# A change to a kernel

A Trainium2 kernel in raw Bass. Each change is traced through the code before it is run; then its result is given, and at the end why.

## The inputs

The reference program's inputs, by name, type and shape:

~~~text
x: float32 [4, 128, 128, 128]
L0_conv_ln_w: float32 [128]
L0_conv_ln_b: float32 [128]
L0_conv_W_in: float32 [512, 128]
L0_conv_conv_w: float32 [256, 4]
L0_conv_conv_b: float32 [256]
L0_conv_W_xproj: float32 [40, 256]
L0_conv_W_dt: float32 [256, 8]
L0_conv_b_dt: float32 [256]
L0_conv_A_log: float32 [256, 16]
L0_conv_D: float32 [256]
L0_conv_W_out: float32 [128, 256]
L1_conv_sw1: float32 [64, 128]
L1_conv_sb1: float32 [64]
L1_conv_sw2: float32 [32, 64]
L1_conv_sb2: float32 [32]
L1_conv_sw3: float32 [16, 32]
L1_conv_sb3: float32 [16]
L1_conv_mw1: float32 [32, 17]
L1_conv_mb1: float32 [32]
L1_conv_mw2: float32 [32, 32]
L1_conv_mb2: float32 [32]
L1_conv_mw3: float32 [16, 32]
L1_conv_mb3: float32 [16]
L1_conv_mw4: float32 [1, 16]
L1_conv_mb4: float32 [1]
~~~

## The kernel

This version passes the check below. Parts that the changes do not touch are left out, as marked.

~~~python
from contextlib import ExitStack
import concourse.bass as bass
from concourse import mybir
F32 = mybir.dt.float32
BF16 = mybir.dt.bfloat16
ALU = mybir.AluOpType
ACT = mybir.ActivationFunctionType
P = 128
L = 512
NS = 16
TAPS = 4
# ... lines 12 to 17 stand in the diff
SLOPE = 0.01
SIGMOID_ZERO = -44.0
EPS = 1e-5
def mamba_sdf_kernel(nc, x, w_in_t, conv_w_t, conv_b, ln_w, ln_b, w_xproj_t, w_dt_t, b_dt, a_log,
                     d_skip, w_out_t, sw1_t, sb1, sw2_t, sb2, sw3, sb3, mw1_t, mw1_pt, mb1, mw2_bd, mb2,
                     mw3_bd, mb3, mw4_bd, mb4, center, group_mean, ones_mean, ident, pick, points, out):
    B, _, N = x.shape
    T = N // L
    PAIRS = T // 2
    with ExitStack() as ctx:
        def sb(name, shape, dt=F32):
            return ctx.enter_context(nc.sbuf_tensor(name, shape, dt))
# ... lines 30 to 68 left out
        X = sb("X", [P, N])
        stats = sb("stats", [P, T, 6])
        mv = sb("mv", [P, 2])
        dev = sb("dev", [P, 1])
        vd = sb("vd", [P, 1])
        lnv = sb("lnv", [P, 1])
        gr = sb("gr", [P, 1])
        gs = sb("gs", [P, 1])
        cen_r = sb("cen_r", [P, P])
        cs = sb("cs", [P, 1])
        s1r = sb("s1r", [P, 64])
        b1r = sb("b1r", [64, 1])
        arena = sb("arena", [P, 56 * L])
        def over(k, n):
            return arena[:, k * L:(k + n) * L]
        def halves(k):
            return over(k, 2).rearrange("p (h l) -> p h l", h=2)
        H = over(0, 2 * HR).rearrange("p (n h l) -> p n h l", n=HR, h=2)
        ch = [halves(16 + 2 * i) for i in range(CR)]
        csb = [over(24 + i, 1) for i in range(CR)]
        dbu = [halves(28 + 2 * i) for i in range(2)]
        dA = [halves(32 + 2 * i) for i in range(2)]
        delta = [halves(36 + 2 * i) for i in range(2)]
        du = [halves(40 + 2 * i) for i in range(2)]
        u = [halves(44 + 2 * i) for i in range(2)]
        sz = [halves(48 + 2 * i) for i in range(2)]
        yo = halves(52)
        exz = halves(54)
        carried = sb("carried", [P, NS, 2])
        bc = [sb(f"bc{i}", [96, L], BF16) for i in range(2)]
        ln = sb("ln", [P, L])
        dts = ln
        xnf = sb("xnf", [P, TAPS - 1 + L])
        ex = sb("ex", [P, 2, L])
        mid = ex[64:96, 0, 0:L // 2].bitcast(BF16)
        w_x = csb[0][:, 0:2 * P]
        tapw = over(16, 2).rearrange("p (k n) -> p k n", n=2 * P)
        t1 = [over(4 * i, 4).rearrange("p (k l) -> p k l", k=GQ) for i in range(4)]
        t2 = [over(16 + 4 * i, 4).rearrange("p (k l) -> p k l", k=GQ) for i in range(4)]
        t3 = [over(32 + 2 * i, 2).rearrange("p (k l) -> p k l", k=2) for i in range(4)]
# ... lines 109 to 114 left out
        ps = ctx.enter_context(nc.psum_tensor("ps", [P, 8, L], F32))
# ... lines 116 to 133 left out
        s_cv, s_kc, s_ec, s_lc, s_rc, s_u = sem("s_conv"), sem("s_limited_c"), sem("s_exp_c"), sem("s_log_c"), sem("s_sigmoid_c"), sem("s_u")
        s_xd, s_hi, s_dts, s_rest, s_mid, s_lo = sem("s_xdbl"), sem("s_bc_high"), sem("s_dt_copied"), sem("s_bc_rest"), sem("s_bc_mid"), sem("s_bc_low")
        s_dt, s_ab, s_rl, s_ed, s_sp, s_del, s_du = sem("s_dt"), sem("s_abs_dt"), sem("s_relu_dt"), sem("s_exp_dt"), sem("s_log_dt"), sem("s_delta"), sem("s_delta_u")
        s_B, s_C, s_mulb, s_dA0, s_dA1 = sem("s_B_spread"), sem("s_C_spread"), sem("s_dBu"), sem("s_decay0"), sem("s_decay1")
        s_dA = [s_dA0, s_dA1]
        s_scan = [sem("s_scan0"), sem("s_scan1")]
        s_Ccp, s_ch, s_sum = sem("s_C_copied"), sem("s_Ch"), sem("s_summed")
        s_yv, s_gate, s_o, s_res, s_st1 = sem("s_y_out"), sem("s_gated"), sem("s_projected"), sem("s_residual"), sem("s_stats1")
# ... lines 142 to 155 left out
        dve_counts = {s_xn: 1, s_car: 1, s_xnf: 1, s_kz: 1, s_last: NS // 4, s_kc: 1, s_rest: 1, s_mid: 2, s_lo: 1,
                      s_del: 1, s_du: 1, s_mulb: NS, s_scan[0]: NS, s_scan[1]: NS, s_yv: 1, s_res: 1, s_st1: 1,
                      s_f1l: 1, s_f2l: 1, s_l1: NG, s_l2: NG, s_lim: 1, s_ob: 1}
        def chunk_zero(eng, counts):
            for s, n in counts.items():
                eng.sem_inc(s, n)
# ... lines 162 to 165 left out
            (pk[:], pick), (s1[:], sw1_t), (bs1[:], sb1), (s2[:], sw2_t), (bs2[:], sb2), (s3[:], sw3), (bs3[:], sb3),
            (m1[:], mw1_t), (m1p[:], mw1_pt), (bm1[:], mb1), (m2[:], mw2_bd), (bm2[:], mb2), (m3[:], mw3_bd),
            (bm3[:], mb3), (m4[:], mw4_bd), (bm4[:], mb4), (pts[:], points),
        ]
        W_ALL = 16 * len(loads)
        XPARTS = 8
        def fresh(eng, value):
            return eng.snap(eng.to_reg(value))
        def plain(eng):
# ... lines 175 to 188 stand in the diff
            chunk_zero(sp, {s_out[0]: 16, s_out[1]: 16})
            for dst, src in loads:
                sp.dma_start(dst, src).then_inc(s_w, 16)
            with sp.Fori(0, B) as b:
                sp.wait_ge(s_ob, b * T + 1)
# ... lines 194 to 200 stand in the diff
            for par in range(2):
                sp.wait_ge(s_out[par], 16 * (B * PAIRS + 1))
        @block.tensor
        def _(pe):
            mm = nc.tensor.matmul
            chunk_zero(pe, pe_counts)
            pe.wait_ge(s_w, W_ALL)
            mm(ps[0:32, 0, 0:P], s3[:, :], m1[:, :], start=True, stop=True).then_inc(s_pe0, 1)
            mm(ps[:, 1, 0:1], m1[:, :], bs3[:, :], start=True, stop=True).then_inc(s_pe0, 1)
# ... lines 210 to 216 left out
            def prep(t, col):
                def center_it():
                    pe.wait_ge(s_rl, t)
                    mm(pp[:, 0, :], cen_r[:, :], X[:, bass.ds(col, L)], start=True, stop=True).then_inc(s_cen, 1)
                def variance():
                    pe.wait_ge(s_sq, t + 1)
                    mm(pp[:, 1, :], omean[:, :].to_broadcast([P, P]), ln[:, :], start=True, stop=True).then_inc(s_var, 1)
                def z(h, start=False):
                    pe.wait_ge(s_xnf, t + 1)
                    if not start:
                        pe.wait_ge(s_res, t - 1)
                    pe.wait_ge(s_zc, t * 2 + h)
                    mm(qp, w_z[:, h * P:(h + 1) * P], xnf[:, TAPS - 1:], start=True, stop=True).then_inc(s_z, 1)
                def conv(h, a):
                    if h == 0 and a == 0:
                        pe.wait_ge(s_xnf, t + 1)
                        pe.wait_ge(s_lv, t + 1)
                    for k in range(a, a + 2):
                        m = mm(pp[:, h, :], w_conv[:, k, h, :], xnf[:, k:k + L], start=k == 0, stop=k == TAPS - 1)
                    if a == 2:
                        m.then_inc(s_cv, 1)
                def xdbl():
                    pe.wait_ge(s_u, t + 1)
                    for h in range(2):
                        m = mm(pp[0:104, 0, :], w_xp[:, h, :], u_of(t)[:, h, :], start=h == 0, stop=h == 1)
                    m.then_inc(s_xd, 1)
                def step_size():
                    pe.wait_ge(s_dts, t + 1)
                    pe.wait_ge(s_rest, t + 1)
                    for h in range(2):
                        m = mm(pp[:, h, :], w_dt[96:104, h, :], dts[96:104, :], start=True, stop=True)
                    m.then_inc(s_dt, 1)
                return center_it, variance, z, conv, xdbl, step_size
# ... lines 250 to 252 left out
            def spread_b(t, n, par):
                if n == 0:
                    pe.wait_ge(s_lo, t + 1)
                pe.wait_ge(s_mulb, t * NS + (n - 1))
# ... lines 257 to 260 left out
            def add_state(t, n):
                if n == 0:
                    pe.wait_ge(s_yv, t)
                pe.wait_ge(s_ch, t * NS + (n + 1))
                for h in range(2):
                    m = mm(y_ps[:, h, :], idn[:, :], ch[n % CR][:, h, :], start=n == 0, stop=n == NS - 1)
                m.then_inc(s_sum, 1)
            def project_out(t, z_ahead):
                pe.wait_ge(s_gate, t + 1)
                pe.wait_ge(s_zc, t * 2 + (4 if z_ahead else 2))
# ... lines 271 to 315 stand in the diff
                cen_()
                var_()
                for h in range(2):
                    for a in (0, 2):
                        conv_(h, a)
                z_(0, True)
                xd_()
                z_(1, True)
                dt_()
# ... lines 325 to 330 stand in the diff
                project_out(t, False)
            def features(t, col, par):
                def first_layer():
                    pe.wait_ge(s_g, t)
                    mm(f_ps[0:64], s1r[:, :], X[:, bass.ds(col, L)], start=True, stop=True).then_inc(s_f1, 1)
                def second_layer():
                    pe.wait_ge(s_f1l, t + 1)
                    plain(pe)
                    mm(f_ps[0:32], s2[:, :], f1, start=True, stop=True).then_inc(s_f2, 1)
                def third_layer():
                    pe.wait_ge(s_f2l, t + 1)
# ... lines 342 to 355 left out
                    for e in range(2):
                        m = mm(m3_ps[64 * e:64 * e + 64, s, :], m3[:, :], t2[k % 4][:, 2 * s + e, :],
                               start=True, stop=True)
                m.then_inc(s_m3, 1)
            def mm4(t, k):
                pe.wait_ge(s_l3, t * NG + (k + 1))
                if k == 1:
                    pe.wait_ge(s_lim, t)
                for quadrant in range(4):
# ... lines 365 to 371 stand in the diff
                    if k >= 2:
                        mm3(t, k - 2)
                    elif not first:
                        mm3(t - 1, NG - 2 + k)
                    if k in (5, 7):
# ... lines 377 to 383 stand in the diff
                            f_b()
                        if k == 4:
                            f_c()
            with pe.Fori(0, B) as b:
                t0 = fresh(pe, b * T + 1)
                pe.wait_ge(s_w, W_ALL)
                group_norm(b * 2, cen[:, :], P)
                pe.wait_ge(s_nb, b * 2 + 1)
                layer0_start(t0)
                walk(pe, b, layer0)
                layer0_end(fresh(pe, b * T + T))
# ... lines 395 to 397 left out
                for f in features(fresh(pe, b * T + 1), 0, 0):
                    f()
                walk(pe, b, layer1)
                t9 = fresh(pe, b * T + T)
# ... lines 402 to 406 left out
        def _(act):
# ... lines 408 to 417 left out
            def prep(t, start=False):
# ... lines 419 to 432 left out
                    act.wait_ge(exp, t + 1)
                    A(v, v, ACT.Ln, bias=1.0).then_inc(log, 1)
                def sigmoid_of(v, log, done):
                    act.wait_ge(log, t + 1)
                    A(v, v, ACT.Exp, scale=-1.0).then_inc(done, 1)
                def copy_z(par, h):
                    act.wait_ge(s_z, t * 2 + (h + 1))
                    if not start:
                        act.wait_ge(s_gate, t - 1)
                    A(sz[par][:, h, :], qp, ACT.Copy).then_inc(s_zc, 1)
                def copy_conv(par, h):
                    act.wait_ge(s_cv, t * 2 + (h + 1))
                    A(u[par][:, h, :], pp[:, h, :], ACT.Identity, bias=cb[:, h:h + 1]).then_inc(s_cc, 1)
                def sigmoid_z(step):
                    if step == 0:
                        exp_of(exz, s_kz, s_ez)
                    if step == 1:
                        log_of(exz, s_ez, s_lz)
                    if step == 2:
                        sigmoid_of(exz, s_lz, s_rz)
                def sigmoid_c(step):
                    if step == 0:
                        exp_of(ex[:, :, :], s_kc, s_ec)
                    if step == 1:
# ... lines 457 to 464 left out
                def linear_parts(par):
# ... lines 466 to 471 left out
                    if not start:
                        act.wait_ge(s_du, t - 1)
                    for h in range(2):
                        m = A(delta[par][:, h, :], pp[:, h, :], ACT.Relu, bias=bdt[:, h:h + 1])
# ... lines 476 to 480 left out
                    A(ex[:, :, :], ex[:, :, :], ACT.Ln, bias=1.0).then_inc(s_sp, 1)
                return square, rstd, copy_conv, sigmoid_c, copy_z, sigmoid_z, parts, linear_parts, softplus
            def decay(t, n, par):
                if n == 0:
                    act.wait_ge(s_del, t + 1)
                for h in range(2):
                    act.wait_ge(s_scan[h], t * NS + (n - 1))
                    A(dA[n % 2][:, h, :], delta[par][:, h, :], ACT.Exp, scale=a_neg[:, h, n:n + 1]).then_inc(s_dA[h], 1)
            def copy_c(t, n):
# ... lines 490 to 513 stand in the diff
                            ez_({10: 0, 11: 1, 14: 2}[n])
                        if n == 11:
                            parts_(1 - par)
                        if n == 12:
# ... lines 518 to 523 stand in the diff
                    act.wait_ge(s_f2, t)
                    A(f1, f_ps[0:64], ACT.Identity, bias=b1r[:, :]).then_inc(s_f1a, 1)
                def second_layer():
                    act.wait_ge(s_f2, t + 1)
                    act.wait_ge(s_gp, t)
                    A(f2, f_ps[0:32], ACT.Identity, bias=bs2[:, :]).then_inc(s_f2a, 1)
                def third_layer():
                    act.wait_ge(s_gp, t + 1)
                    A(g[par], f_ps, ACT.Copy).then_inc(s_g, 1)
                return first_layer, second_layer, third_layer
# ... lines 534 to 546 left out
                act.wait_ge(s_m3, t * NG + (k + 1))
                act.wait_ge(s_m4, t * (NG // 2) + (k // 2 - 1))
                act.wait_ge(s_l3, t * NG + (k - 1))
                A(t3[k % 4], m3_ps, ACT.Relu, bias=bm3s[:, 1:2], scale=1 - SLOPE)
                A(t3s[k % 2], m3_ps, ACT.Identity, bias=bm3s[:, 0:1], scale=SLOPE).then_inc(s_t3, 1)
            def sdf(t):
                act.wait_ge(s_lim, t + 1)
                A(sg, sg, ACT.Exp, scale=-1.0).then_inc(s_e, 1)
                act.wait_ge(s_e, t + 1)
# ... lines 556 to 567 stand in the diff
                    if k >= 2:
                        bias3(t, k - 2)
                    elif not first:
# ... lines 571 to 577 stand in the diff
                            f_b()
                        if k == 4:
                            f_c()
            act.wait_ge(s_dve0, 1)
            with act.Fori(0, B) as b:
                t0 = fresh(act, b * T + 1)
                group_norm(b * 2)
                act.wait_ge(s_nb, b * 2 + 1)
                sq_, rs_, cc_, ec_, zc_, ez_, parts_, lp_, sp_ = prep(t0, True)
                sq_()
                rs_()
                for h in range(2):
                    cc_(0, h)
                for step in range(3):
                    ec_(step)
                for h in range(2):
                    zc_(0, h)
                parts_(0)
                lp_(0)
                sp_()
                for step in range(3):
# ... lines 599 to 604 stand in the diff
                t1st = fresh(act, b * T + 1)
                for f in features(t1st, 0):
                    f()
                for k in range(2):
                    bias1(t1st, k, 0)
                walk(act, b, layer1)
                t9 = fresh(act, b * T + T)
                bias3(t9, NG - 2)
                bias3(t9, NG - 1)
                sdf(t9)
        @block.gpsimd
        def _(pool):
            chunk_zero(pool, pool_counts)
            def gate(t, par):
                pool.wait_ge(s_yv, t + 1)
                pool.wait_ge(s_sz, t + 1)
                nc.gpsimd.tensor_tensor(yo, yo, sz[par], ALU.mult).then_inc(s_gate, 1)
            def times_c(t, n):
                pool.wait_ge(s_Ccp, t * NS + (n + 1))
                pool.wait_ge(s_scan[0], t * NS + (n + 1))
                pool.wait_ge(s_scan[1], t * NS + (n + 1))
                pool.wait_ge(s_sum, t * NS + (n + 1 - CR))
                c = csb[n % CR].rearrange("p (o l) -> p o l", o=1).to_broadcast([P, 2, L])
                nc.gpsimd.tensor_tensor(ch[n % CR], H[:, n % HR, :, :], c, ALU.mult).then_inc(s_ch, 1)
            def silu_c(t, par):
                pool.wait_ge(s_rc, t + 1)
                nc.gpsimd.tensor_tensor(u[par], u[par], ex[:, :, :], ALU.mult).then_inc(s_u, 1)
# ... lines 632 to 643 stand in the diff
            def bias1_last(t, k, par):
                if k == 0:
                    pool.wait_ge(s_g, t + 1)
                pool.wait_ge(s_m2, t * (2 * NG) + 2 * (k - 3))
                q = GQ * k + GQ - 2
                features = g[par].rearrange("p (o l) -> p o l", o=1).to_broadcast([P, 2, L])
                quads = ptb[:, q:q + 2].rearrange("p (q o) -> p q o", o=1).to_broadcast([P, 2, L])
                nc.gpsimd.tensor_tensor(t1[k % 4][:, GQ - 2:, :], features, quads, ALU.add).then_inc(s_t1p, 1)
# ... lines 652 to 662 stand in the diff
                    elif not first:
                        leaky3(t - 1, NG - 2 + k)
            with pool.Fori(0, B) as b:
                t0 = fresh(pool, b * T + 1)
                silu_c(t0, 0)
                silu_z(t0, 0)
                walk(pool, b, layer0)
                gate(b * T + T, 1)
                t1st = fresh(pool, b * T + 1)
                bias1_last(t1st, 0, 0)
                bias1_last(t1st, 1, 0)
                walk(pool, b, layer1)
                t9 = fresh(pool, b * T + T)
# ... lines 676 to 678 left out
        def _(dve):
            V = nc.vector
            chunk_zero(dve, dve_counts)
            dve.wait_ge(s_w, W_ALL)
            V.memset(epsc[:, :], EPS).then_inc(s_dve0, 1)
            win = w_x.rearrange("p (o n) -> p o n", o=1).to_broadcast([P, TAPS, 2 * P])
            V.tensor_tensor(w_conv[:, :, :, :].rearrange("p k h n -> p k (h n)"), tapw, win, ALU.mult).then_inc(s_dve0, 1)
            dve.wait_ge(s_act0, 1)
            V.tensor_scalar(a_neg[:, :, :], a_neg[:, :, :], -1.0, None, ALU.mult).then_inc(s_dve0, 1)
            dve.wait_ge(s_pe0, 2)
            V.tensor_copy(gw[:, :], ps[0:32, 0, 0:P]).then_inc(s_dve0, 1)
            V.tensor_tensor(gb[:, :], bm1[:, :], ps[:, 1, 0:1], ALU.add).then_inc(s_dve0, 1)
            V.tensor_scalar(bm3s[:, 0:1], bm3[:, :], SLOPE, None, ALU.mult).then_inc(s_dve0, 1)
            V.tensor_scalar(bm3s[:, 1:2], bm3[:, :], 1 - SLOPE, None, ALU.mult).then_inc(s_dve0, 1)
            dve.wait_ge(s_dve0, 7)
            V.tensor_scalar(ptb[:, :], pts[:, :], m1p[:, :], gb[:, :], ALU.mult, ALU.add).then_inc(s_dve0, 1)
            dve.wait_ge(s_dve0, 8)
            def group_norm(k):
                plain(dve)
                V.bn_aggr(mv[:, :], stats[:, :, :]).then_inc(s_mv, 1)
                dve.wait_ge(s_gm, k + 1)
                dve.wait_ge(s_mv, k + 1)
                V.tensor_tensor(dev[:, :], mv[:, 0:1], pp[:, 0, 0:1], ALU.subtract).then_inc(s_dev, 1)
                dve.wait_ge(s_dev, k + 1)
                V.scalar_tensor_tensor(out=vd[:, :], in0=dev[:, :], scalar=dev[:, :], in1=mv[:, 1:2],
                                       op0=ALU.mult, op1=ALU.add).then_inc(s_vd, 1)
                dve.wait_ge(s_gr, k + 1)
                V.scalar_tensor_tensor(out=gs[:, :], in0=pp[:, 0, 0:1], scalar=-1.0, in1=gr[:, :],
                                       op0=ALU.mult, op1=ALU.mult).then_inc(s_gs, 1)
                dve.wait_ge(s_cs, k + 1)
            def prep(t):
                def normed():
                    dve.wait_ge(s_rs, t + 1)
                    V.scalar_tensor_tensor(out=ln[:, :], in0=pp[:, 0, :], scalar=cs[:, :], in1=ln[:, :],
                                           op0=ALU.add, op1=ALU.mult).then_inc(s_xn, 1)
                def affine(carry):
                    dve.wait_ge(s_cv, t * 2)
                    dve.wait_ge(s_z, t * 2)
                    if carry:
                        V.tensor_copy(xnf[:, 0:TAPS - 1], xnf[:, L:L + TAPS - 1]).then_inc(s_car, 1)
                    else:
                        V.memset(xnf[:, 0:TAPS - 1], 0.0).then_inc(s_car, 1)
                    dve.wait_ge(s_car, t + 1)
                    dve.wait_ge(s_xn, t + 1)
                    V.tensor_scalar(xnf[:, TAPS - 1:], ln[:, :], lnw[:, :], lnb[:, :], ALU.mult, ALU.add).then_inc(s_xnf, 1)
                def limit_c(par):
                    dve.wait_ge(s_cc, t * 2 + 2)
                    V.tensor_scalar(ex[:, :, :], u[par], SIGMOID_ZERO, None, ALU.max).then_inc(s_kc, 1)
                def limit_z(par):
                    dve.wait_ge(s_zc, t * 2 + 2)
                    dve.wait_ge(s_sz, t)
                    V.tensor_scalar(exz, sz[par], SIGMOID_ZERO, None, ALU.max).then_inc(s_kz, 1)
                def parts(par):
                    dve.wait_ge(s_hi, t + 1)
                    dve.wait_ge(s_xnf, t + 1)
                    dve.wait_ge(s_u, t + 1)
                    V.tensor_tensor(ln[0:96, :], pp[0:96, 0, :], bc[par][:, :], ALU.subtract).then_inc(s_rest, 1)
                    dve.wait_ge(s_rest, t + 1)
                    V.tensor_copy(bc[par][32:64, :], ln[32:64, :]).then_inc(s_mid, 1)
                    V.tensor_copy(mid, ln[64:96, :]).then_inc(s_mid, 1)
                    dve.wait_ge(s_mid, t * 2 + 2)
                    V.tensor_tensor(bc[par][64:96, :], ln[64:96, :], mid, ALU.subtract).then_inc(s_lo, 1)
                def steps(par):
                    dve.wait_ge(s_sp, t + 1)
                    dve.wait_ge(s_rl, t + 1)
                    V.tensor_tensor(delta[par], delta[par], ex[:, :, :], ALU.add).then_inc(s_del, 1)
                    dve.wait_ge(s_del, t + 1)
                    V.tensor_tensor(du[par], delta[par], u[par], ALU.mult).then_inc(s_du, 1)
                return normed, affine, limit_c, limit_z, parts, steps
            def times_b(t, n, par):
                dve.wait_ge(s_B, t * NS + (n + 1))
                dve.wait_ge(s_scan[1], t * NS + (n - 1))
                if n == 0:
                    dve.wait_ge(s_du, t + 1)
                bb = B_ps[n % 2].rearrange("p (o l) -> p o l", o=1).to_broadcast([P, 2, L])
                V.tensor_tensor(dbu[n % 2], du[par], bb, ALU.mult).then_inc(s_mulb, 1)
            def keep_last(t, n, first):
                if n == 0 and first:
                    dve.sem_inc(s_last, 1)
                    return
                dve.wait_ge(s_scan[0], t * NS + n)
                dve.wait_ge(s_scan[1], t * NS + n)
                m, k = (n - 4) % NS, (n - 4) % HR
                V.tensor_copy(carried[:, m:m + 4, :], H[:, k:k + 4, :, L - 1]).then_inc(s_last, 1)
            def scan(t, n):
                dve.wait_ge(s_mulb, t * NS + (n + 1))
                dve.wait_ge(s_ch, t * NS + (n + 1 - HR))
                dve.wait_ge(s_last, t * (NS // 4) + n // 4)
                for h in range(2):
                    dve.wait_ge(s_dA[h], t * NS + (n + 1))
                    V.tensor_tensor_scan(H[:, n % HR, h, :], dA[n % 2][:, h, :], dbu[n % 2][:, h, :],
                                         carried[:, n, h:h + 1], ALU.mult, ALU.add).then_inc(s_scan[h], 1)
            def y_out(t, par):
                dve.wait_ge(s_sum, t * NS + NS)
                dve.wait_ge(s_o, t)
                for h in range(2):
                    m = V.scalar_tensor_tensor(out=yo[:, h, :], in0=u[par][:, h, :], scalar=dsk[:, h:h + 1],
                                               in1=y_ps[:, h, :], op0=ALU.mult, op1=ALU.add)
                m.then_inc(s_yv, 1)
            def residual(t, col, i):
                xc = X[:, bass.ds(col, L)]
                st = stats[:, bass.ds(i, 1), :].rearrange("p o s -> p (o s)")
                dve.wait_ge(s_o, t + 1)
                V.tensor_tensor(xc, xc, qp, ALU.add).then_inc(s_res, 1)
# ... lines 783 to 794 stand in the diff
                    scan(t, n)
                    if n == 3 and not first:
# ... lines 797 to 804 stand in the diff
                            lc_(1 - par)
                        if n == 9:
                            lz_(1 - par)
                        if n == 11:
                            pa_(1 - par)
                        if n == 14:
                            st_(1 - par)
            def leaky(ap, s):
                V.scalar_tensor_tensor(out=ap, in0=ap, scalar=SLOPE, in1=ap, op0=ALU.mult, op1=ALU.max).then_inc(s, 1)
            def features(t):
                def first_layer():
                    dve.wait_ge(s_f1a, t + 1)
                    leaky(f1, s_f1l)
                def second_layer():
# ... lines 819 to 825 left out
                dve.wait_ge(s_t1p, t * NG + (k + 1))
                leaky(flat(t1[k % 4]), s_l1)
            def leaky2(t, k):
                dve.wait_ge(s_t2, t * (2 * NG) + (2 * k + 2))
                leaky(flat(t2[k % 4]), s_l2)
            def limit(t):
                dve.wait_ge(s_m4, t * (NG // 2) + NG // 2)
                dve.wait_ge(s_ob, t)
                V.tensor_scalar(sg, m4_ps, bm4[:, :], SIGMOID_ZERO, ALU.add, ALU.max).then_inc(s_lim, 1)
# ... lines 835 to 846 stand in the diff
                        limit(t - 1)
                    if k == 6 and not first:
                        if par == 1:
                            dve.wait_ge(s_out[0], pair * 16)
# ... lines 851 to 857 stand in the diff
                            f_b()
            with dve.Fori(0, B) as b:
                t0 = fresh(dve, b * T + 1)
                dve.wait_ge(s_x, (b + 1) * (16 * XPARTS))
                for par in range(2):
                    dve.wait_ge(s_out[par], b * (16 * PAIRS) + 16)
                plain(dve)
                with dve.Fori(0, T) as i:
                    V.bn_stats(stats[:, bass.ds(i, 1), :].rearrange("p o s -> p (o s)"), X[:, bass.ds(i * L, L)]).then_inc(s_st, 1)
                dve.wait_ge(s_st, (b + 1) * T)
                group_norm(b * 2)
                V.tensor_scalar(cen_r[:, :], cen[:, :], gr[:, :], None, ALU.mult).then_inc(s_agg, 1)
                V.tensor_copy(cs[:, :], ps[:, 7, 0:1]).then_inc(s_h0, 1)
                V.memset(carried[:, :, :], 0.0).then_inc(s_h0, 1)
# ... lines 872 to 874 left out
                n_, a_, lc_, lz_, pa_, st_ = prep(t0)
# ... lines 876 to 881 left out
                times_b(t0, 0, 0)
                walk(dve, b, layer0)
                t9 = fresh(dve, b * T + T)
                y_out(t9, 1)
                residual(t9, (T - 1) * L, T - 1)
                dve.wait_ge(s_st1, t9 + 1)
                group_norm(b * 2 + 1)
                V.tensor_scalar(s1r[:, :], s1[:, :], gr[:, :], None, ALU.mult).then_inc(s_agg, 1)
                V.tensor_tensor(b1r[:, :], bs1[:, :], ps[0:64, 7, 0:1], ALU.add).then_inc(s_nw, 1)
# ... lines 891 to 893 left out
                t1st = fresh(dve, b * T + 1)
# ... lines 895 to 897 left out
                walk(dve, b, layer1)
                t9 = fresh(dve, b * T + T)
                limit(t9)
                dve.wait_ge(s_out[1], (b * PAIRS + PAIRS) * 16)
                sdf(t9, (T - 1) * L, 1)
def kernel(**inputs):
# ... lines 904 to 911 left out
    def halves(a):
        return np.ascontiguousarray(a.reshape(2, P, -1).transpose(1, 0, 2))
    def col(a):
        return np.ascontiguousarray(a.reshape(-1, 1))
    xp_t = q["L0_conv_W_xproj"].T
# ... lines 917 to 921 left out
    for j in range(4):
        mw2_bd[32 * j:32 * j + 32, 32 * j:32 * j + 32] = mw2.T
        mw3_bd[32 * j:32 * j + 32, 16 * j:16 * j + 16] = mw3.T
# ... lines 925 to 940 left out
    arrays = dict(
        x=q["x"].reshape(B, C, Hh * Ww),
        w_in_t=np.ascontiguousarray(q["L0_conv_W_in"].T),
        conv_w_t=np.ascontiguousarray(q["L0_conv_conv_w"].T),
        conv_b=halves(q["L0_conv_conv_b"].reshape(-1, 1))[:, :, 0],
        ln_w=col(q["L0_conv_ln_w"]), ln_b=col(q["L0_conv_ln_b"]),
        w_xproj_t=halves(xp_t),
        w_dt_t=np.ascontiguousarray(q["L0_conv_W_dt"].T.reshape(DTR, 2, P)),
        b_dt=halves(q["L0_conv_b_dt"].reshape(-1, 1))[:, :, 0],
        a_log=halves(q["L0_conv_A_log"]),
        d_skip=halves(q["L0_conv_D"].reshape(-1, 1))[:, :, 0],
        w_out_t=halves(q["L0_conv_W_out"].T),
        sw1_t=q["L1_conv_sw1"].T, sb1=col(q["L1_conv_sb1"]), sw2_t=q["L1_conv_sw2"].T, sb2=col(q["L1_conv_sb2"]),
        sw3=q["L1_conv_sw3"], sb3=col(q["L1_conv_sb3"]),
        mw1_t=np.tile(mw1[:, :16].T, (1, 4)), mw1_pt=col(np.tile(mw1[:, 16], 4)), mb1=col(np.tile(q["L1_conv_mb1"], 4)),
        mw2_bd=mw2_bd, mb2=col(np.tile(q["L1_conv_mb2"], 4)), mw3_bd=mw3_bd, mb3=col(np.tile(q["L1_conv_mb3"], 8)),
        mw4_bd=mw4_bd, mb4=col(np.tile(q["L1_conv_mb4"], P)),
# ... lines 958 to 969 left out
~~~

## The check

Each version is built for the chip and then run in the instruction-level simulator with its race detector on. The run must end, and the outputs must be finite and agree with the reference within bounds. A version can fail by a data race, a semaphore race, a deadlock, NaN or inf, wrong values, a read of memory that it has not written, or a refusal by the build. The simulator fills memory that was never written with NaN and refuses most reads of bytes that still belong to an earlier tile. The race detector takes semaphore waits and drains, with what follows from them, as order. Queue order serves between TensorE's matmuls and transposes, except in the row-tile case below; on another engine it does not order a compute instruction's write after an earlier compute instruction's read, whatever the distance. It also counts as data races, when nothing orders them, two engines on one PSUM bank and 32-partition quadrant, reads included; two matmuls from different row tiles of one tiling mode into one bank and quadrant; and two Pool instructions in which different Q7 cores both read or both write the same 16 partitions, the cores being counted from each operand's start partition. A wait on an engine's compute instruction covers its earlier compute instructions. Most reads of SBUF or PSUM bytes last written under another tensor's name are refused, padding included.

## Change 1, to the kernel above

~~~diff
--- before.py
+++ after.py
@@ -12,6 +12,7 @@
 DTR = 8
 HR = 8
 CR = 4
+CATCH_UP = 9
 LAG = 3
 GQ = 4
 NG = 8
@@ -175,14 +176,14 @@
             eng.sem_inc(s_carry, 1)
         def walk(eng, b, chunk):
             for par in range(2):
-                chunk(fresh(eng, b * T + (1 + par)), fresh(eng, b * PAIRS + 1), par, par * L, par, par == 0, False)
+                chunk(fresh(eng, b * T + (1 + par)), fresh(eng, b * PAIRS + 1), par, par * L, par, par == 0, 2)
             with eng.Fori(1, PAIRS - 1) as j:
                 for par in range(2):
                     chunk(fresh(eng, b * T + j * 2 + (1 + par)), fresh(eng, b * PAIRS + j + 1), j * 2 + par,
-                          fresh(eng, j * (2 * L) + par * L), par, False, False)
+                          fresh(eng, j * (2 * L) + par * L), par, False, 2)
             for par in range(2):
                 i = T - 2 + par
-                chunk(fresh(eng, b * T + (i + 1)), fresh(eng, b * PAIRS + PAIRS), i, i * L, par, False, par == 1)
+                chunk(fresh(eng, b * T + (i + 1)), fresh(eng, b * PAIRS + PAIRS), i, i * L, par, False, 1 - par)
         block = ctx.enter_context(nc.Block())
         @block.sync
         def _(sp):
@@ -194,7 +195,7 @@
                 for k in range(XPARTS):
                     w = N // XPARTS
                     sp.dma_start(X[:, k * w:(k + 1) * w], x[b, :, k * w:(k + 1) * w]).then_inc(s_x, 16)
-                def chunk(t, pair, i, col, par, first, last):
+                def chunk(t, pair, i, col, par, first, ahead):
                     sp.wait_ge(s_ob, t + 1)
                     sp.dma_start(out[b, :, bass.ds(col, L)], ob[par]).then_inc(s_out[par], 16)
                 walk(sp, b, chunk)
@@ -271,45 +272,44 @@
                 for h in range(2):
                     m = mm(qp, w_out[:, h, :], yo[:, h, :], start=h == 0, stop=h == 1)
                 m.then_inc(s_o, 1)
-            def layer0(t, pair, i, col, par, first, last):
+            def layer0(t, pair, i, col, par, first, ahead):
                 par_now[0] = 1 - par
-                if not last:
+                if ahead:
                     cen_, var_, z_, conv_, xd_, dt_ = prep(t + 1, col + L)
+                if ahead == 2:
+                    next_cen = prep(t + 2, col + 2 * L)[0]
                 for n in range(NS):
                     if n + 2 < NS:
                         spread_b(t, n + 2, par)
-                    elif not last:
+                    elif ahead:
                         spread_b(t + 1, n + 2 - NS, 1 - par)
                     if n + 1 < NS:
                         spread_c(t, n + 1, par)
-                    elif not last:
+                    elif ahead:
                         spread_c(t + 1, 0, 1 - par)
-                    if not last:
-                        if n == 0:
-                            cen_()
-                        if n == 1:
-                            var_()
+                    if n == 0 and ahead:
+                        var_()
                     if n < LAG:
                         if not first:
                             add_state(t - 1, NS - LAG + n)
-                    elif n == 4:
-                        add_state(t, 0)
-                    elif n == 5:
-                        add_state(t, 1)
-                        add_state(t, 2)
-                    elif n > 5:
+                    elif n == CATCH_UP:
+                        add_state(t, n - LAG - 1)
                         add_state(t, n - LAG)
+                    elif n > LAG:
+                        add_state(t, n - LAG - (1 if n < CATCH_UP else 0))
                     if n == 6 and not first:
                         project_out(t - 1, True)
-                    if not last:
-                        if 3 <= n <= 6:
-                            conv_((n - 3) // 2, 2 * ((n - 3) % 2))
-                        if n in (8, 9):
-                            z_(n - 8)
+                    if ahead:
+                        if 2 <= n <= 5:
+                            conv_((n - 2) // 2, 2 * (n % 2))
+                        if n in (7, 8):
+                            z_(n - 7)
                         if n == 11:
                             xd_()
                         if n == 12:
                             dt_()
+                    if n == NS - 1 and ahead == 2:
+                        next_cen()
             def layer0_start(t):
                 par_now[0] = 0
                 cen_, var_, z_, conv_, xd_, dt_ = prep(t, 0)
@@ -325,6 +325,7 @@
                 spread_b(t, 0, 0)
                 spread_b(t, 1, 0)
                 spread_c(t, 0, 0)
+                prep(t + 1, L)[0]()
             def layer0_end(t):
                 for n in range(NS - LAG, NS):
                     add_state(t, n)
@@ -365,7 +366,7 @@
                     m = mm(m4_ps[32 * quadrant:32 * quadrant + 32, :], m4[:, k // 2, :],
                            t3[(k - 1 + quadrant // 2) % 4][:, quadrant % 2, :], start=k == 1, stop=k == NG - 1)
                 m.then_inc(s_m4, 1)
-            def layer1(t, pair, i, col, par, first, last):
+            def layer1(t, pair, i, col, par, first, ahead):
                 f_a, f_b, f_c = features(t + 1, col + L, 1 - par)
                 for k in range(NG):
                     mm2(t, k)
@@ -377,7 +378,7 @@
                         mm4(t, k - 4)
                     if k in (1, 3) and not first:
                         mm4(t - 1, NG - 4 + k)
-                    if not last:
+                    if ahead:
                         if k == 0:
                             f_a()
                         if k == 2:
@@ -490,24 +491,25 @@
                 act.wait_ge(s_C, t * NS + (n + 1))
                 act.wait_ge(s_ch, t * NS + (n + 1 - CR))
                 A(csb[n % CR], C_ps, ACT.Copy).then_inc(s_Ccp, 1)
-            def layer0(t, pair, i, col, par, first, last):
+            def layer0(t, pair, i, col, par, first, ahead):
                 sq_, rs_, cc_, ec_, zc_, ez_, parts_, lp_, sp_ = prep(t + 1)
+                next_sq = prep(t + 2)[0]
                 for n in range(NS):
                     if n + 1 < NS:
                         decay(t, n + 1, par)
                         copy_c(t, n + 1)
-                    elif not last:
+                    elif ahead:
                         decay(t + 1, 0, 1 - par)
                         copy_c(t + 1, 0)
-                    if not last:
+                    if ahead:
                         if n == 0:
-                            sq_()
-                        if n == 1:
                             rs_()
-                        if n in (5, 6):
-                            cc_(1 - par, n - 5)
-                        if n in (7, 8, 9):
+                        if n in (4, 6):
+                            cc_(1 - par, (n - 4) // 2)
+                        if n in (7, 8):
                             ec_(n - 7)
+                        if n == 8:
+                            ec_(2)
                         if n in (8, 9):
                             zc_(1 - par, n - 8)
                         if n in (10, 11, 14):
@@ -518,6 +520,8 @@
                             lp_(1 - par)
                         if n == 13:
                             sp_()
+                    if n == NS - 1 and ahead == 2:
+                        next_sq()
             def features(t, par):
                 def first_layer():
                     act.wait_ge(s_f1, t + 1)
@@ -556,12 +560,12 @@
                 A(sg, sg, ACT.Ln, bias=1.0).then_inc(s_le, 1)
                 act.wait_ge(s_le, t + 1)
                 A(sg, sg, ACT.Exp, scale=-1.0).then_inc(s_sg, 1)
-            def layer1(t, pair, i, col, par, first, last):
+            def layer1(t, pair, i, col, par, first, ahead):
                 f_a, f_b, f_c = features(t + 1, 1 - par)
                 for k in range(NG):
                     bias2(t, k, 0)
                     nxt = (t, k + 2, par) if k + 2 < NG else (t + 1, k + 2 - NG, 1 - par)
-                    ahead = k + 2 < NG or not last
+                    ahead = k + 2 < NG or ahead > 0
                     if ahead:
                         bias1(*nxt)
                     bias2(t, k, 1)
@@ -571,7 +575,7 @@
                         bias3(t - 1, NG - 2 + k)
                     if k == 5 and not first:
                         sdf(t - 1)
-                    if not last:
+                    if ahead:
                         if k == 0:
                             f_a()
                         if k == 2:
@@ -599,6 +603,7 @@
                     ez_(step)
                 decay(t0, 0, 0)
                 copy_c(t0, 0)
+                prep(t0 + 1)[0]()
                 walk(act, b, layer0)
                 group_norm(b * 2 + 1)
                 act.wait_ge(s_nb, b * 2 + 2)
@@ -632,12 +637,12 @@
             def silu_z(t, par):
                 pool.wait_ge(s_rz, t + 1)
                 nc.gpsimd.tensor_tensor(sz[par], sz[par], exz, ALU.mult).then_inc(s_sz, 1)
-            def layer0(t, pair, i, col, par, first, last):
+            def layer0(t, pair, i, col, par, first, ahead):
                 for n in range(NS):
-                    if n == 9 and not last:
+                    if n == 9 and ahead:
                         silu_c(t + 1, 1 - par)
                     times_c(t, n)
-                    if n == 14 and not last:
+                    if n == 14 and ahead:
                         silu_z(t + 1, 1 - par)
                     if n == 3 and not first:
                         gate(t - 1, 1 - par)
@@ -652,11 +657,11 @@
             def leaky3(t, k):
                 pool.wait_ge(s_t3, t * NG + (k + 1))
                 nc.gpsimd.tensor_tensor(t3[k % 4], t3[k % 4], t3s[k % 2], ALU.add).then_inc(s_l3, 1)
-            def layer1(t, pair, i, col, par, first, last):
+            def layer1(t, pair, i, col, par, first, ahead):
                 for k in range(NG):
                     if k + 2 < NG:
                         bias1_last(t, k + 2, par)
-                    elif not last:
+                    elif ahead:
                         bias1_last(t + 1, k + 2 - NG, 1 - par)
                     if k >= 2:
                         leaky3(t, k - 2)
@@ -783,12 +788,12 @@
                 dve.wait_ge(s_res, t + 1)
                 plain(dve)
                 V.bn_stats(st, xc).then_inc(s_st1, 1)
-            def layer0(t, pair, i, col, par, first, last):
+            def layer0(t, pair, i, col, par, first, ahead):
                 n_, a_, lc_, lz_, pa_, st_ = prep(t + 1)
                 for n in range(NS):
                     if n + 1 < NS:
                         times_b(t, n + 1, par)
-                    elif not last:
+                    elif ahead:
                         times_b(t + 1, 0, 1 - par)
                     if n % 4 == 0:
                         keep_last(t, n, first)
@@ -797,8 +802,8 @@
                         y_out(t - 1, 1 - par)
                     if n == 7 and not first:
                         residual(t - 1, col - L, i - 1)
-                    if not last:
-                        if n == 2:
+                    if ahead:
+                        if n == 1:
                             n_()
                             a_(True)
                         if n == 6:
@@ -835,12 +840,12 @@
             def sdf(t, col, par):
                 dve.wait_ge(s_sg, t + 1)
                 V.tensor_tensor(ob[par], sg, X[:, bass.ds(col, L)], ALU.add).then_inc(s_ob, 1)
-            def layer1(t, pair, i, col, par, first, last):
+            def layer1(t, pair, i, col, par, first, ahead):
                 f_a, f_b = features(t + 1)
                 for k in range(NG):
                     if k + 1 < NG:
                         leaky1(t, k + 1)
-                    elif not last:
+                    elif ahead:
                         leaky1(t + 1, 0)
                     leaky2(t, k)
                     if k == 4 and not first:
@@ -851,7 +856,7 @@
                         else:
                             dve.wait_ge(s_out[1], (pair - 1) * 16)
                         sdf(t - 1, col - L, 1 - par)
-                    if not last:
+                    if ahead:
                         if k == 1:
                             f_a()
                         if k == 3:
~~~

### Trace

1. The hunks in order.
 - Constants: `CATCH_UP = 9` is added.
 - `walk`: the Boolean `last` becomes a count `ahead`: 2 normally, 1 for chunk T-2, 0 for chunk T-1.
 - SP: a parameter rename.
 - PE `layer0`: the centring matmul (pp bank 0, `s_cen`) moves to n=15 of the chunk before; `var_` goes from n=1 to 0; convs from 3..6 to 2..5; z from 8,9 to 7,8; `add_state` is re-spaced.
 - PE `layer0_start`: centres chunk 1.
 - PE `layer1`: rename.
 - ACT `layer0`: square moves to n=15 (ln, `s_sq`), `rs_` to 0, `cc_` from 5,6 to 4,6 (u, pp), `ec_(2)` from 9 to 8.
 - ACT `layer1`: rename, including a local assignment to `ahead`.
 - ACT prologue: one square for t0+1.
 - Pool: renames.
 - DVE: `n_()` and `a_(True)` move from n=2 to n=1; renames.

2. Walk tail. Chunk T-3 has ahead=2 and centres T-1. Chunk T-2 has ahead=1, so it finishes the preparation of T-1 and centres nothing further. Chunk T-1 has 0. The prologue centres chunk 1. Every chunk is centred exactly once, and squares pair with centres.

3. Does early centring overwrite pp bank 0 or `ln` while in use? For chunk t+2, `pe.wait_ge(s_rl, t)` with that argument waits for the Relu of chunk t+1, the last printed read of the pp banks for it. At n=14 PE has run `spread_b(t+1, 0)`, which waits `s_lo` at t+2, so the `ln` reads of `parts` are over. The dts matmul is earlier on PE's queue. The square's own wait is left out; if it waits `s_cen`, as its pairing suggests, all this carries over. Nothing overwrites the bank before `normed`, and conv waits `s_xnf` and `s_lv`. Nothing printed contradicts safety here.

4. `add_state` by hand: n=4..8 add states 0..4; n=9 adds 5 and 6; n=10..15 add 7..12; the next chunk's n=0..2 add 13..15. All sixteen appear once, in order. `times_c(n)` waits for the sum of state n-4, issued no later than PE's iteration n. `spread_c(n+1)` is issued before that sum for n=4..9 and after it for n=10..15, and of Pool `copy_c(n+1)` needs only `times_c(n-3)`. No cycle.

5. z at 7 and 8: z(0) waits `s_res` at t, which DVE gives at n=7 after PE's `project_out` at n=6. z(1) waits for the copy at ACT n=8, which follows z(0). ACT's `copy_c(9)` there needs `spread_c(9)`, which PE issues at n=8 before z(1). It closes.

6. `cc_` at ACT n=4. It writes `u[1 - par][:, 0, :]` for chunk t+1. Who still reads that buffer? Chunk t-1 shares the parity. DVE runs `scan(t, n)` and then, `if n == 3 and not first`, `y_out(t - 1, 1 - par)`, whose `in0=u[par][:, h, :]` with that argument is `u[1 - par]`. The question is whether ACT's write is ordered after this read.

7. Waits on ACT up to that write, in chunk t. At n=4 it runs `decay(t, 5, par)`: `act.wait_ge(s_scan[h], t * NS + (n - 1))` asks t*16+4. The scan counters begin at 16 and t at 1, so t*16+4 is reached by scan index 3. `y_out` comes after scan 3 on DVE, so this wait does not cover it. In the old position n=5, `decay(t, 6)` asked t*16+5, scan index 4, which follows `y_out`; that was a covering wait.

8. Other routes to `y_out`:
 - `copy_c(t, 5)` waits `s_ch` at t*16+2, which is `times_c(1)`; Pool's `gate(t-1)`, which waits `s_yv`, comes only after `times_c(3)`.
 - `copy_c(t, 5)` also waits `s_C` for `spread_c(5)`, issued at PE n=4. Before it PE runs `spread_b(t, 6)`, which waits `s_mulb` at t*16+5, the product of index 4. DVE issues that at the start of its n=3, before scan 3 and `y_out`.
 - PE's own wait on `y_out` is `pe.wait_ge(s_yv, t)` in `add_state(t, 0)`, which at n=4 stands after `spread_c(5)`. Lines 257 to 260 hold part of the spreads and are left out; the printed waits give no such edge.
 - `copy_conv` waits only `s_cv` at (t+1)*2+1. The h=0 conv is issued at PE n=2 and 3, ahead of `add_state(t, 0)`; its wait `s_xnf` reaches DVE n=1.
 - `rs_` at n=0 depends on `s_var`, earlier still.

9. So ACT may write half 0 of `u` while DVE still reads it for y. Engines are independent and ordered only by semaphores, as the Trainium skill's architecture overview says. Concrete trip: t is the second chunk, par=1, first=False; `y_out` of chunk 0 reads `u[0]` and `cc_(0, 0)` writes `u[0][:, 0, :]`. With first=True no `y_out` runs, so chunk 0 is clean. The half written at n=6 follows `decay(t, 7)`, scan 5, and is ordered.

10. `ec_(2)` at n=8: it follows `ec_(1)` with a wait on the log semaphore, and Pool's `silu_c` at n=9 waits `s_rc`. It closes. DVE `n_()` at n=1 waits `s_rs` from ACT n=0; `affine` waits old conv and z counts. It closes.

11. ACT `layer1`: `ahead = k + 2 < NG or ahead > 0` now overwrites the parameter. In the last chunk ahead enters as 0, but at k=0 it becomes True, and `if ahead:` with k=0 runs `f_a()`. That waits `act.wait_ge(s_f1, t + 1)` for a chunk whose matmul PE skips, since PE's own `ahead` is 0. At k=6 the value stays True, so `bias1` for a nonexistent chunk is issued too. ACT stops there, PE's later `mm` waits on ACT starve, and SP never sees its last output. This is a certain hang, but at the end of layer 1 of the first batch.

12. Ranking. The unordered `u` write is met in the second chunk of layer 0, long before the end of layer 1. It rests on missing order rather than on timing, so a detector that judges by waits should flag it on any schedule. The layer 1 hang stands behind it and would show if the race were not reported first. The forecast is a data race on `u` between ACT's `cc_` and DVE's `y_out`.

Verdict before the run: it fails with a data race (chance of passing: 2 in 100).

### Result

The version failed with a data race.

~~~text
RaceCondition: Single-core race (core 0)
WRITE(arena) without proper synchronization with prior op READ(arena) which is DVE instruction #138, but this WRITE is only synchronized with DVE instructions through #137.
Prior Instruction I-7507 : DVE TensorScalarPtr wait:S[s_projected]>=R[DVE_tmp_7499] out=[dt.float32@arena_set+26624:[[28672, 128], [1, 512]]] in=[dt.float32@arena_set+22528:[[28672, 128], [1, 512]], dt.float32@dsk_set:[[2, 128], [1, 1]], dt.float32@ps_set:[[4096, 128], [1, 512]]] op0=AluOpType.mult reverse0=False op1=AluOpType.add reverse1=False apply_transpose=False is_tensor_scalar_addr=False is_scalar_tensor_tensor=True is_tensor_tensor_scan=False negate_second_output=False 
Current Instruction I-3299 : ACT Activation wait:S[s_conv]>=R[Activation_tmp_3296] out=[dt.float32@arena_set+22528:[[28672, 128], [1, 512]]] in=[dt.float32@ps_set+1024:[[4096, 128], [1, 512]], dt.float32@cb_set:[[2, 128], [1, 1]], 1, 0] func=ActivationFunctionType.Identity  update:S[s_conv_biased]++1
~~~

## Trying a fix

Steps 6 to 9 found it: READ #138 is `y_out` half 0, writing `yo` at 26624 (52 * 512); offset 22528 (44 * 512) is `u[0]`, written by `copy_conv`. ACT's coverage stops at #137. The write needs `s_yv`. The patch also mends step 11's overwritten `ahead`.

~~~diff
--- before.py
+++ after.py
@@ -444,4 +444,5 @@
                 def copy_conv(par, h):
                     act.wait_ge(s_cv, t * 2 + (h + 1))
+                    act.wait_ge(s_yv, t - 1)
                     A(u[par][:, h, :], pp[:, h, :], ACT.Identity, bias=cb[:, h:h + 1]).then_inc(s_cc, 1)
                 def sigmoid_z(step):
@@ -566,6 +567,6 @@
                     bias2(t, k, 0)
                     nxt = (t, k + 2, par) if k + 2 < NG else (t + 1, k + 2 - NG, 1 - par)
-                    ahead = k + 2 < NG or ahead > 0
-                    if ahead:
+                    more = k + 2 < NG or ahead > 0
+                    if more:
                         bias1(*nxt)
                     bias2(t, k, 1)
~~~

With `prep(t + 1)` the new wait asks `s_yv` for t, which `y_out(t - 1)` gives from the initial count of 1. That instruction follows scan 3 and needs nothing from ACT after its n=4 write, so no cycle appears. At a batch start the count is already met. `more` leaves `ahead` at 0 in the last chunk. The left-out waits behind early centring and the square remain the main risk. Chance of passing: 85 in 100.

The patched version passed the check.

The pass shows that the two hunks together satisfy the check; neither was run alone, so `more` by itself is not proven, and the patched version was not run on a chip. The wait cures the race: it names the read that must finish. ACT's half 0 copy gives up overlap with `y_out`; for h=1 the wait adds nothing new. By the printed waits, setting `cc_` back to n=5 would also cure the race, at the cost of that part of the change; this was not run.

## Why change 1 failed

The rule is the Trainium skill's architecture overview: engines run independently and only semaphores order them. Before the change, the wait in `decay(t, 6, par)` protected the copy incidentally: it reached scan index 4, which follows `y_out` on DVE. PE gives the `s_sum` and `s_o` counts that `y_out` waits for before the conv that ACT copies, but no wait holds ACT's write until DVE has done the read, so a chip could compute y from the wrong u; not run.

The trace in hindsight. The forecast was right, and by the reported cause. Steps 6 to 9 decided it. One step needs correcting. Step 11 says "`bias1` for a nonexistent chunk is issued too": that holds only for the build, which puts it on ACT's queue. In a run ACT already blocks in `f_a()` at k=0 of the last chunk, so it never reaches k=6. Its hang finding otherwise follows from the code, not run; the patched version lacks it, since `more` leaves `ahead` alone. The result settles the doubt in step 8 about the left-out spread lines: they gave no order. Step 3 rested on the square's unseen wait, and step 8 partly on the unseen `rs_` wait; the check of the patched version reported nothing against the early square.

To carry over. When a write is moved one iteration earlier in a software-pipelined loop, recompute the count of the incidental wait in front of it and check that it still covers the last reader of that buffer on the other engine.
